# A change to a kernel

A Trainium2 kernel in raw Bass. Each change is traced through the code before it is run; then its result is given, and at the end why.

## The inputs

From the reference program:

~~~python
kernel_name = 'mk_dlrm_tower_d1_rec_r8_325c94'
~~~

The reference program's inputs, by name, type and shape:

~~~text
dense_ctx: float32 [2048, 16]
ids: int32 [2048, 40]
tbl_0: float32 [12500, 64]
tbl_1: float32 [1250, 64]
tbl_2: float32 [1250, 64]
tbl_3: float32 [125000, 64]
tbl_4: float32 [1250, 64]
tbl_5: float32 [12500, 64]
tbl_6: float32 [125000, 64]
tbl_7: float32 [1000, 64]
tbl_8: float32 [1000, 64]
tbl_9: float32 [125000, 64]
tbl_10: float32 [12500, 64]
tbl_11: float32 [1250, 64]
tbl_12: float32 [12500, 64]
tbl_13: float32 [1250, 64]
tbl_14: float32 [1000, 64]
tbl_15: float32 [1250, 64]
tbl_16: float32 [1250, 64]
tbl_17: float32 [1250, 64]
tbl_18: float32 [1250, 64]
tbl_19: float32 [1250, 64]
tbl_20: float32 [1000, 64]
tbl_21: float32 [1000, 64]
tbl_22: float32 [1250, 64]
tbl_23: float32 [1000, 64]
tbl_24: float32 [1250, 64]
tbl_25: float32 [12500, 64]
tbl_26: float32 [12500, 64]
tbl_27: float32 [1250, 64]
tbl_28: float32 [1250, 64]
tbl_29: float32 [12500, 64]
tbl_30: float32 [1250, 64]
tbl_31: float32 [1000, 64]
tbl_32: float32 [1000, 64]
tbl_33: float32 [1000, 64]
tbl_34: float32 [1000, 64]
tbl_35: float32 [1250, 64]
tbl_36: float32 [1250, 64]
tbl_37: float32 [1000, 64]
tbl_38: float32 [1000, 64]
tbl_39: float32 [1250, 64]
W_top1: float32 [796, 512]
b_top1: float32 [512]
W_top2: float32 [512, 256]
b_top2: float32 [256]
W_top3: float32 [256, 1]
L0_rec_W: float32 [780, 64, 64]
~~~

## The kernel

This version passes the check below. Parts that the changes do not touch are left out, as marked.

~~~python
import concourse.bass as bass
import concourse.mybir as mybir
import numpy as np
from contextlib import ExitStack
B, F, D, DENSE = 2048, 40, 64, 16
N1, N2 = 512, 256
P128 = 128
SIZES = (512, 512, 512, 512)
GROUPS = len(SIZES)
GB = max(SIZES)
FIRST_ROW = [sum(SIZES[:_g]) for _g in range(GROUPS)]
TILES = [_s // P128 for _s in SIZES]
PAIRS = F // 2
# ... lines 14 to 20 stand in the diff
HOT_ROWS, HOT_TILES = 125, 8
HOT_IDS, HOT_TABLES = J0, J0 + 2 * JP
# ... lines 23 to 67 stand in the diff
GROUP_UNITS = [group_units(_g) for _g in range(GROUPS)]
# ... lines 69 to 98 stand in the diff
def quads_before(a):
    if a < P_SLOTS:
        return 0
    g, x = divmod(a - P_SLOTS, A_COUNT)
    return g * QUADS + x // 2 + 1
def strip_ends(x, strip):
    if x == QUADS - 2 and A_COUNT % 2:
        return strip > 1
    return x + 1 in PART_ENDS
def unit_pairs(item):
    k = item[1]
    if item[0] == "d":
# ... lines 111 to 122 stand in the diff
    return sum(on_pool(x) for x in range(i))
def dve_sums(i):
    return i - act_sums(i) - pool_sums(i)
def v_slot(g, k):
    return 2 * J0 + k - J0 if k >= J0 else g % 2 * J0 + k
# ... lines 128 to 143 stand in the diff
        at += cols
    return place, -(-at // CHUNK)
W_PLACES = [w_layout(_g) for _g in range(min(GROUPS, 2))]
W_LOADS = [W_PLACES[min(_g, 1)][1] for _g in range(GROUPS)]
CHUNKS = [(_g, _x) for _g in range(GROUPS) for _x in range(W_LOADS[_g])]
# ... lines 149 to 155 stand in the diff
    W_LAST[w_of(_n)[0]] = _n
    W_FIRST.setdefault(w_of(_n)[0], _n)
W_CUTS, W_APART = 4, 2
# ... lines 159 to 209 stand in the diff
    for m in range(RUN_END):
        end += gathers(m) * GATHER_US
        landed[m] = end + 2.2
    owed, sums = [], []
    out, marks, count, now, due, pair = list(HOT_STEPS), [], {"main": 0, "red": 0, "mlp": 0, "ztr": 0}, HOT_US, TIES_US, JP
    issued, pool = RUN_END, end
    for at, step in enumerate(steps):
        if step[0] == "main":
            need = pair_needed(step)
            while pair <= need:
# ... lines 220 to 228 left out
                pair += 1
        if pair < issued and landed[pair] <= now and (pair < 2 * PAIRS or count["main"] >= U0[pair // PAIRS - 1] + 4):
            out.append(("tr", *divmod(pair, PAIRS)))
            now += STEP_US["tr"]
            pair += 1
# ... lines 234 to 240 stand in the diff
            pool = max(pool, now) + SUM_US
        room = int(step_us(steps[at + 1]) / 1.9) if at + 1 < len(steps) else 0
        room = max(room, 1 + int((now - due) / SPACE_US[0]) if count["main"] < RAMP_UNITS else 0)
# ... lines 244 to 250 stand in the diff
                pool, due = max(pool + GATHER_US + PAUSE_US, now), due + SPACE_US[0]
            else:
                pool = max(pool + GATHER_US, now + 1.9 * extra)
                if extra + 1 >= room:
                    due = max(now + 1.9 * extra - 1.0, due) + SPACE_US[issued // PAIRS]
# ... lines 256 to 262 left out
for _s in PE_STEPS:
    if _s[0] == "main":
        _units += 1
    elif _s[0] == "tr":
        TR_UNIT.append(_units - 0.5 + 0.0001 * len(TR_UNIT))
U_USES = [s for s in PE_STEPS if s[0] != "red"]
U_AT = {s: k for k, s in enumerate(U_USES)}
def act_order():
# ... lines 271 to 292 stand in the diff
    AX = mybir.AxisListType
    ctx = ExitStack()
    with ctx:
        def sb(name, shape, dt=fp32):
            return ctx.enter_context(nc.sbuf_tensor(name, shape, dt))
        def sem(name):
# ... lines 299 to 309 stand in the diff
        b1s = sb("b1s", [P128, N1 // P128])
        b2s = sb("b2s", [P128, N2 // P128])
        h1 = sb("h1", [P128, N1 // P128, GB])
        stage = sb("stage", [P128, STAGE_SLOTS, GB // P128, P128])
        idx = sb("idx", [P128, B // P128, F], i32)
        ident = sb("ident", [P128, P128])
        sel = sb("sel", [P128, 63])
        ranks = sb("ranks", [P128, HOT_TILES])
        rest = sb("rest", [P128, 512])
        Ups = ctx.enter_context(nc.psum_tensor("Ups", [P128, U_SLOTS, 2, 512], fp32))
        Zps = ctx.enter_context(nc.psum_tensor("Zps", [P128, 2, 512], fp32))
        idx_loaded = sem("idx_loaded")
        idx_rest = sem("idx_rest")
        rested = sem("rested")
        consts_loaded = sem("consts_loaded")
        ranks_made = sem("ranks_made")
        ids_loaded = [sem(f"ids_loaded{n}") for n in range(2)]
        ids_zeroed = sem("ids_zeroed")
        ids_spread = sem("ids_spread")
        hot_loaded = [sem(f"hot_loaded{n}") for n in range(JP)]
        hot_made = sem("hot_made")
        hot_read = sem("hot_read")
        back_done = sem("back_done")
        vn_done = sem("vn_done")
        ident_zeroed = sem("ident_zeroed")
        ident_ready = sem("ident_ready")
        sel_zeroed = sem("sel_zeroed")
# ... lines 337 to 342 stand in the diff
        main_done = sem("main_done")
        red_done = sem("red_done")
        ztr_done = sem("ztr_done")
        mlp_done = sem("mlp_done")
        mul_done = sem("mul_done")
        sums_act = sem("sums_act")
# ... lines 349 to 356 stand in the diff
        z_done = sem("z_done")
        mlp_out = sem("mlp_out")
        y_written = sem("y_written")
        block = ctx.enter_context(nc.Block())
        def wait(eng, s, value):
            if value > 0:
                eng.wait_ge(s, value)
        def natural_rows(m, t):
            g, r = divmod(m, PAIRS)
# ... lines 366 to 371 stand in the diff
                eng.wait_ge(v_done, m + 1)
            else:
# ... lines 374 to 380 stand in the diff
        def _(sp):
            sp.dma_start(idx[:, :TILES[0], :], ids[:, :TILES[0], :]).then_inc(idx_loaded, 16)
            for r in range(JP):
                j = 2 * (JP - 1 - r)
                if r < 2:
                    ends = (j, j + 2) if r == 0 else (0, j + 2)
                    sp.wait_ge(ids_zeroed, r + 1)
                    sp.dma_start(V[0:P128:32, HOT_IDS + ends[0]:HOT_IDS + ends[1], :].bitcast(i32),
                                 ids_hot[ends[0]:ends[1], :].partition_broadcast(4)).then_inc(ids_loaded[r], 16)
# ... lines 390 to 393 left out
            sp.dma_start(idx[:, TILES[0]:, :], ids[:, TILES[0]:, :]).then_inc(idx_rest, 16)
            for c, (group, load) in enumerate(CHUNKS):
                if c == W_SLOTS:
                    for dst, src in (
# ... lines 398 to 400 left out
                        (b1s[:, :], b1),
                        (b2s[:, :], b2),
                    ):
                        sp.dma_start(dst, src).then_inc(consts_loaded, 16)
                if c >= W_SLOTS:
# ... lines 406 to 414 stand in the diff
                    if c >= W_SLOTS and cut:
                        sp.wait_ge(main_done, min(W_LAST[c - W_SLOTS] + 1 + W_APART * cut, W_FIRST[c] - 8))
                    sp.dma_start(wf[:, c % W_SLOTS, at:at + CHUNK // W_CUTS],
                                 w_units[:, x * CHUNK + at:x * CHUNK + at + CHUNK // W_CUTS]
                                 ).then_inc(wf_loaded[c % W_SLOTS], 16)
            sp.wait_ge(y_written, 16 * GROUPS)
        @block.gpsimd
        def _(pool):
            pool.memset(ident[:, :], 0.0).then_inc(ident_zeroed, 1)
# ... lines 424 to 426 left out
            pool.iota(ranks[:, :], pattern=[[1, HOT_TILES]], base=0, channel_multiplier=HOT_TILES,
                      allow_small_or_imprecise_dtypes=True).then_inc(ranks_made, 1)
            pool.wait_ge(idx_loaded, 16)
            pool.wait_ge(ident_ready, 1)
# ... lines 431 to 440 stand in the diff
                    e = D >> s + 1
                    if s:
                        pool.wait_ge(halved, adds + s)
                    if s < 5:
                        pool.tensor_tensor(p[:, :, :e], p[:, :, :e], p[:, :, e:2 * e], ALU.add).then_inc(halved, 1)
                pool.tensor_tensor(zB[:, t, at:at + 4 * JP], p[:, :, 0], p[:, :, 1], ALU.add).then_inc(sums_pool, 1)
            for m in range(JP, GROUPS * PAIRS):
                g, r = divmod(m, PAIRS)
                if m == PAIRS:
# ... lines 450 to 455 stand in the diff
                        while m >= RUN_END and summed < len(POOL_SUMS) and POOL_SUMS[summed][1] <= issued:
                            row_sums(POOL_SUMS[summed][0])
                            summed += 1
                        issued += m >= RUN_END
                        mark = next(marks) if m >= RUN_END else None
                        if mark:
                            kind, count = mark
                            pool.wait_ge({"main": main_done, "red": red_done, "mlp": mlp_done}[kind], count)
# ... lines 464 to 473 left out
            for i, _ in POOL_SUMS[summed:]:
                row_sums(i)
        @block.scalar
        def _(act):
            for step in ACT_STEPS:
# ... lines 479 to 489 stand in the diff
                        last.then_inc(sums_act, 1)
                    continue
                rows = SIZES[g]
                if kind == "v":
                    slot = U_AT[("tr", g, x)] % U_SLOTS
                    act.wait_ge(tr_done, x + 1)
                    act.copy(V[:, v_slot(g, PAIRS - 1 - x), :rows], Ups[:, slot, 0, :rows]).then_inc(v_done, 1)
                elif kind == "vn":
                    slot = U_AT[("back", 0, x)] % U_SLOTS
                    at = P128 * (JP - 1 - x)
                    act.wait_ge(back_done, x + 1)
                    act.copy(VN[:, 0, :, at:at + P128],
                             Ups[:, slot, 0, :].rearrange("p (t e) -> p t e", e=P128)).then_inc(vn_done, 1)
                elif kind == "mix":
                    k, a = UNITS[x][1][1], A_INDEX[x]
                    wait_v(act, g * PAIRS + PAIRS - 1 - k)
                    wait(act, red_done, quads_before(a))
                    lo, hi = slice(0, D), slice(D, 2 * D)
# ... lines 508 to 542 stand in the diff
                        act.dma_start(y[FIRST_ROW[g]:FIRST_ROW[g] + rows, :].rearrange("(t n) o -> t (n o)", n=P128),
                                      z[0:P128:32, H2, :P128]).then_inc(y_written, 16)
        @block.vector
        def _(dve):
# ... lines 547 to 549 left out
            dve.memset(sel[:, :], 0.0).then_inc(sel_zeroed, 1)
            dve.wait_ge(sel_zeroed, 1)
            dve.memset(sel[:, 31:32], 1.0).then_inc(sel_ready, 1)
            dve.wait_ge(ranks_made, 1)
            for r in range(JP):
# ... lines 555 to 561 left out
                for x in range(HOT_TILES):
                    n = HOT_TILES * r + x
                    before, last = divmod(n - HOT_SLOTS, HOT_TILES)
                    if n >= HOT_SLOTS and last == HOT_TILES - 1:
                        dve.wait_ge(tr_done, before + 1)
                    elif n >= HOT_SLOTS:
                        dve.wait_ge(hot_read, (HOT_TILES - 1) * before + last + 1)
# ... lines 569 to 579 stand in the diff
            owed, copied = None, PAIRS
            for n in range(TOTAL):
                while copied < GROUPS * PAIRS and TR_UNIT[copied] < n:
                    g, r = divmod(copied, PAIRS)
                    slot = U_AT[("tr", g, r)] % U_SLOTS
                    dve.wait_ge(tr_done, copied + 1)
                    if r < JP:
                        dve.wait_ge(mul_done, J_LAST[g - 1] + 1)
                    elif g > 1:
                        dve.wait_ge(mul_done, U0[g - 1])
                    dve.tensor_copy(V[:, v_slot(g, PAIRS - 1 - r), :SIZES[g]], Ups[:, slot, 0, :SIZES[g]]
                                    ).then_inc(v_copied, 1)
                    copied += 1
# ... lines 593 to 599 stand in the diff
                    elif i >= 0 and on_pool(i):
                        dve.wait_ge(sums_pool, pool_sums(i + 1))
                    elif i >= 0:
# ... lines 603 to 609 stand in the diff
                    p = P[:, A_INDEX[n] % P_SLOTS, :, :rows]
                    if unit[0] == "d":
                        v = p
                        dve.wait_ge(mixed, D_AT.index(n) + 1)
                    else:
                        jp = v_slot(g, unit[2])
                        v = V[:, jp:jp + 1, :rows].to_broadcast([P128, 2, rows])
                        wait(dve, red_done, quads_before(A_INDEX[n]))
                    dve.tensor_tensor(p, Ups[:, slot, :, :rows], v, ALU.mult).then_inc(mul_done, 1)
# ... lines 619 to 631 stand in the diff
            pe.wait_ge(sel_ready, 1)
            def wait_slot(step):
                at = U_AT[step] - U_SLOTS
                if at < 0:
                    return
                kind, g, x = U_USES[at]
                if kind == "main":
                    pe.wait_ge(mul_done, x + 1)
                elif kind == "tr":
                    wait_v(pe, g * PAIRS + x)
# ... lines 642 to 648 stand in the diff
                kind, g, x = step
                size = SIZES[g]
                if kind != "red":
                    wait_slot(step)
                    slot = U_AT[step] % U_SLOTS
                if kind == "tr" and (g, x) < (0, JP):
                    j = HOT_TABLES + 2 * (JP - 1 - x)
                    pe.wait_ge(hot_loaded[x], 16 * 2)
                    for c in range(HOT_TILES):
                        n = HOT_TILES * x + c
                        pe.wait_ge(hot_made, n + 1)
                        for f in range(2):
                            last = pe.matmul(Ups[D * f:D * f + D, slot, 0, :], V[:HOT_ROWS, j + f, D * c:D * c + D],
                                             hot(n)[:, f, :], start=c == 0, stop=c == HOT_TILES - 1)
                        if c < HOT_TILES - 1:
                            last.then_inc(hot_read, 1)
                    last.then_inc(tr_done, 1)
                elif kind == "back":
                    pe.wait_ge(v_done, x + 1)
                    for t in range(TILES[0]):
                        last = pe.transpose(Ups[:, slot, 0, P128 * t:P128 * (t + 1)],
                                            V[:, v_slot(0, PAIRS - 1 - x), P128 * t:P128 * (t + 1)], ident[:, :])
                    last.then_inc(back_done, 1)
                elif kind == "tr":
                    m = g * PAIRS + x
                    pe.wait_ge(landed(m), 16 * ring_count(m))
                    for t in range(TILES[g]):
                        last = pe.transpose(Ups[:, slot, 0, P128 * t:P128 * (t + 1)], natural_rows(m, t), ident[:, :])
                    last.then_inc(tr_done, 1)
                elif kind == "main":
                    unit = UNITS[x][1]
                    k = unit[1]
                    c, at = w_of(x)
                    pe.wait_ge(wf_loaded[c % W_SLOTS], 16 * W_CUTS * (c // W_SLOTS + 1))
                    wait_v(pe, g * PAIRS + PAIRS - 1 - k)
                    for strip in range(4):
# ... lines 685 to 691 stand in the diff
                            else:
                                bank, pair = b, k
                                if unit[0] == "d":
                                    bank = int(b == strip // 2)
                                    pair = k + 2 * bank + b
                                last = pe.matmul(Ups[out, slot, bank, :size],
                                                 wf[rows, c % W_SLOTS, at + 32 * strip:at + 32 * strip + 32],
                                                 V[rows, v_slot(g, pair), :size], start=True, stop=True)
                    last.then_inc(main_done, 1)
                elif kind == "red":
                    part, at = z_part(x)
# ... lines 703 to 754 stand in the diff
                    last.then_inc(mlp_done, 1)
def kernel(**inputs):
    import concourse.bacc as bacc
    from concourse.bass_utils import run_bass_kernel_spmd
    W = np.asarray(inputs["L0_rec_W"])
    W1 = np.asarray(inputs["W_top1"])
# ... lines 761 to 763 left out
    def pair(a, b):
        i, j = min(ORDER[a], ORDER[b]), max(ORDER[a], ORDER[b])
        return first[i] + j, ORDER[a] > ORDER[b]
    wu = np.zeros((2, D, W_SETS[-1] * CHUNK), W.dtype)
    w1 = np.zeros((P128, ZT, N1), W1.dtype)
# ... lines 769 to 778 stand in the diff
                    n, swapped = pair(i, j)
                    wu[rows, :, at + D * half:at + D * half + D] = W[n].T if turned != swapped else W[n]
    for n, item in enumerate(A_ITEMS):
# ... lines 782 to 798 stand in the diff
        "w2": np.ascontiguousarray(inputs["W_top2"]),
        "b2": np.ascontiguousarray(np.asarray(inputs["b_top2"]).reshape(-1, P128).T),
        "w3": np.ascontiguousarray(np.asarray(inputs["W_top3"]).reshape(-1, P128).T),
# ... lines 802 to 812 stand in the diff
~~~

## The check

Each version is built for the chip and then run in the instruction-level simulator with its race detector on. The run must end, and the outputs must be finite and agree with the reference within bounds. A version can fail by a data race, a semaphore race, a deadlock, NaN or inf, wrong values, a read of memory that it has not written, or a refusal by the build. The simulator fills memory that was never written with NaN and refuses most reads of bytes that still belong to an earlier tile. The race detector takes semaphore waits and drains, with what follows from them, as order. Queue order serves between TensorE's matmuls and transposes, except in the row-tile case below; on another engine it does not order a compute instruction's write after an earlier compute instruction's read, whatever the distance. It also counts as data races, when nothing orders them, two engines on one PSUM bank and 32-partition quadrant, reads included; two matmuls from different row tiles of one tiling mode into one bank and quadrant; and two Pool instructions in which different Q7 cores both read or both write the same 16 partitions, the cores being counted from each operand's start partition. A wait on an engine's compute instruction covers its earlier compute instructions. Most reads of SBUF or PSUM bytes last written under another tensor's name are refused, padding included.

## Change 1, to the kernel above

~~~diff
--- before.py
+++ after.py
@@ -14,7 +14,11 @@
 JP = 4
 J0 = PAIRS - JP
 B_ROWS = 16
+LATE = 4
+C_KEYS = (15, 14, 13, 12)
+ROWS = ("b", "c")
 B_PAIRS = 2 * B_ROWS * 2 * JP
+C_PAIRS = 2 * len(C_KEYS) * 2 * LATE
 ORDER = list(range(F))
 for _a, _b in ((31, 35), (23, 36), (21, 39)):
     ORDER[_a], ORDER[_b] = _b, _a
@@ -23,45 +27,48 @@
 def row_items(k):
     last = J0 if k < B_ROWS else PAIRS
     out = [("b", k)] if k < B_ROWS else []
-    out += [("a", k, jp) for jp in range(last - 1, k, -1)]
+    out += [("a", k, jp) for jp in range(last - 1, k, -1) if not (k < LATE and jp in C_KEYS)]
     return out + ([("d", k)] if k % 4 == 0 else [])
 A_US, DVE_US, ACT_US, HOT_US = 1.33, 1.15, 3.83, 42.0
-RAMP_TO, A_LAST = 10, 8
+RAMP_TO, A_LAST, POOL_FROM, AHEAD = 10, 2, 40, 3
+def ready(item, k):
+    return k <= (AHEAD if item[0] == "c" else item[1] + AHEAD)
 def ramp_units(a_items, b_items):
     here = {k: max(HOT_US, 14.0 + 10.4 * (J0 - k)) for k in range(PAIRS)}
     out, a, i, now, act = [], 0, 0, HOT_US, HOT_US
     while a_items[a][1] >= RAMP_TO:
         a_here, b_here = here[a_items[a][1]], here[b_items[i][1]]
         if b_here <= now and act <= now + DVE_US:
-            out.append((b_items[i], True))
+            out.append((b_items[i], "A"))
             i, act, now = i + 1, max(act, now + DVE_US) + ACT_US, now + DVE_US
         elif a_here <= now:
-            out.append((a_items[a], False))
+            out.append((a_items[a], ""))
             a, now = a + 1, now + A_US
         elif b_here <= now:
-            out.append((b_items[i], False))
+            out.append((b_items[i], "D"))
             i, now = i + 1, now + 2 * DVE_US
         else:
             now = min(a_here, b_here)
     a0, i0 = a, i
     apart = (len(a_items) - A_LAST - a0) / (len(b_items) - i0)
     while a < len(a_items) or i < len(b_items):
-        if i < len(b_items) and a >= a0 + apart * (i - i0) and b_items[i][1] >= a_items[a][1]:
-            out.append((b_items[i], i % 6 != 5))
+        if i < len(b_items) and a >= a0 + apart * (i - i0) and ready(b_items[i], a_items[a][1]):
+            out.append((b_items[i], "AAAAAD"[i % 6] if i < POOL_FROM else "AAPAADAAPA"[i % 10]))
             i += 1
         else:
-            out.append((a_items[a], False))
+            out.append((a_items[a], ""))
             a += 1
     return out
 def group_units(g):
-    a_items = [item for k in reversed(range(PAIRS)) for item in row_items(k) if item[0] != "b"]
+    a_items = [item for k in reversed(range(PAIRS)) for item in row_items(k) if item[0] not in ROWS]
     b_items = [("b", k, t) for k in reversed(range(B_ROWS)) for t in range(TILES[g])]
+    b_items += [("c", k, t) for k in C_KEYS for t in range(TILES[g])]
     if g == 0:
         return [item for item, _ in ramp_units(a_items, b_items)]
     out, i = [], 0
     for a, item in enumerate(a_items):
         out.append(item)
-        while i < len(b_items) and a >= 3 + 1.86 * i:
+        while i < len(b_items) and a >= 3 + 1.32 * i:
             out.append(b_items[i])
             i += 1
     return out
@@ -69,30 +76,34 @@
 U0 = [sum(len(_u) for _u in GROUP_UNITS[:_g]) for _g in range(GROUPS + 1)]
 UNITS = [(_g, _u) for _g in range(GROUPS) for _u in GROUP_UNITS[_g]]
 TOTAL = len(UNITS)
-A_AT = [_n for _n in range(TOTAL) if UNITS[_n][1][0] != "b"]
-B_AT = [_n for _n in range(TOTAL) if UNITS[_n][1][0] == "b"]
+A_AT = [_n for _n in range(TOTAL) if UNITS[_n][1][0] not in ROWS]
+B_AT = [_n for _n in range(TOTAL) if UNITS[_n][1][0] in ROWS]
 A_INDEX = {_n: _a for _a, _n in enumerate(A_AT)}
 B_INDEX = {_n: _b for _b, _n in enumerate(B_AT)}
-A_ITEMS = [_u for _u in GROUP_UNITS[0] if _u[0] != "b"]
+A_ITEMS = [_u for _u in GROUP_UNITS[0] if _u[0] not in ROWS]
 A_COUNT = len(A_ITEMS)
 QUADS = (A_COUNT + 1) // 2
 D_AT = [_n for _n in range(TOTAL) if UNITS[_n][1][0] == "d"]
 PART = 32
-PART_ENDS = (QUADS - 2 * PART, QUADS - PART, QUADS)
-ZT = 2 * len(PART_ENDS) + 1
-ZB_TILE = ZT - 2
+PART_ENDS = (QUADS - PART, QUADS)
+ZB_TILE = 2 * len(PART_ENDS)
+ZT = ZB_TILE + 3
 H2 = ZB_TILE - 2
-DENSE_ROW = 16
-RAMP_SUMS = [_act for _u, _act in ramp_units(A_ITEMS, [_u for _u in GROUP_UNITS[0] if _u[0] == "b"]) if _u[0] == "b"]
-B0 = [sum(B_ROWS * _t for _t in TILES[:_g]) for _g in range(GROUPS + 1)]
+C_ROWS = C_PAIRS + DENSE
+RAMP_SUMS = [_by for _u, _by in ramp_units(A_ITEMS, [_u for _u in GROUP_UNITS[0] if _u[0] in ROWS]) if _u[0] in ROWS]
+B0 = [sum((B_ROWS + len(C_KEYS)) * _t for _t in TILES[:_g]) for _g in range(GROUPS + 1)]
 def z_part(q):
     part = sum(q >= end for end in PART_ENDS)
     return part, q - (PART_ENDS[part - 1] if part else 0)
 def z_place(block, half):
     part, at = z_part(block // 4)
-    if part == 0:
-        return 32 * (block % 4) + at + PART_ENDS[0] * half, 0
-    return 32 * (block % 4) + at, 2 * part - 1 + half
+    return 32 * (block % 4) + at, 2 * part + half
+def z_column(unit):
+    if unit[0] == "b":
+        return 4 * JP * (B_ROWS - 1 - unit[1])
+    return B_PAIRS + 4 * LATE * C_KEYS.index(unit[1])
+def z_columns_free(g, unit):
+    return 2 * g - (unit[0] == "b")
 def quad_units(q):
     g, x = divmod(q, QUADS)
     return [A_AT[g * A_COUNT + a] for a in range(2 * x, min(2 * x + 2, A_COUNT))]
@@ -111,12 +122,13 @@
         return [(0, 1, 2 * k, 2 * k + 1, False, 0), (0, 0, 2 * k + 2, 2 * k + 3, True, 1),
                 (1, 0, 2 * k + 4, 2 * k + 5, False, 0), (1, 1, 2 * k + 6, 2 * k + 7, True, 1)]
     return [(b, h, 2 * k + b, 2 * item[2] + h, False, b) for b in range(2) for h in range(2)]
+SUM_TURN = "AAAPAADAAAPAADAAPAAD"
+def sums_by(i):
+    return RAMP_SUMS[i] if i < len(RAMP_SUMS) else SUM_TURN[(i - len(RAMP_SUMS)) % len(SUM_TURN)]
 def on_act(i):
-    if i < len(RAMP_SUMS):
-        return RAMP_SUMS[i]
-    return i % 6 != 5
+    return sums_by(i) == "A"
 def on_pool(i):
-    return i >= len(RAMP_SUMS) and not on_act(i)
+    return sums_by(i) == "P"
 def act_sums(i):
     return sum(on_act(x) for x in range(i))
 def pool_sums(i):
@@ -128,16 +140,18 @@
 U_SLOTS, P_SLOTS, PB_SLOTS, STAGE_SLOTS = 3, 8, 3, 4
 HOT_SLOTS = P_SLOTS
 LAG = 3
-MLP_STEPS = N1 // P128 + N2 // P128 + 1
+HALF = GB // 2
+L1_STEPS, L2_STEPS = 2 * N1 // P128, 2 * N2 // P128
+MLP_STEPS = L1_STEPS + L2_STEPS + 1
 W_COLS, WB_COLS = 2 * D, 2 * JP * D
 CHUNK, W_SLOTS = 10 * W_COLS, 3
 def w_layout(g):
     at, place = 0, {}
     for unit in GROUP_UNITS[g]:
-        item = unit[:2] if unit[0] == "b" else unit
+        item = unit[:2] if unit[0] in ROWS else unit
         if item in place:
             continue
-        cols = WB_COLS if item[0] == "b" else W_COLS
+        cols = WB_COLS if item[0] in ROWS else W_COLS
         if at % CHUNK + cols > CHUNK:
             at += CHUNK - at % CHUNK
         place[item] = at
@@ -149,7 +163,7 @@
 W_SETS = [0, W_LOADS[0], W_LOADS[0] + W_LOADS[1]]
 def w_of(n):
     g, unit = UNITS[n]
-    at = W_PLACES[min(g, 1)][0][unit[:2] if unit[0] == "b" else unit]
+    at = W_PLACES[min(g, 1)][0][unit[:2] if unit[0] in ROWS else unit]
     return sum(W_LOADS[:g]) + at // CHUNK, at % CHUNK
 W_LAST, W_FIRST = {}, {}
 for _n in range(TOTAL):
@@ -159,51 +173,60 @@
 J_LAST = [max(_n for _n in range(TOTAL) if UNITS[_n][0] == _g and UNITS[_n][1][1] >= J0) for _g in range(GROUPS)]
 def gathers(m):
     return 0 if m < JP else 2 * TILES[m // PAIRS]
+STAGED = PAIRS - JP - LATE
+def kept(m):
+    return not JP <= m % PAIRS < PAIRS - LATE
 def stage_index(m):
     g, r = divmod(m, PAIRS)
-    return g * (PAIRS - JP) + r - JP
+    return g * STAGED + r - JP
 def ring_count(m):
     g, r = divmod(m, PAIRS)
-    if r < JP:
+    if kept(m):
         return sum(gathers(x * PAIRS + r) for x in range(g + 1))
     return sum(gathers(x) for x in range(m + 1)
-               if x % PAIRS >= JP and (stage_index(m) - stage_index(x)) % STAGE_SLOTS == 0)
+               if not kept(x) and (stage_index(m) - stage_index(x)) % STAGE_SLOTS == 0)
 RUN_END, TIES_US, RAMP_UNITS = JP + 4, 40.0, 60
 HOT_STEPS = [("tr", 0, 0)] + [s for _r in range(1, JP) for s in (("tr", 0, _r), ("back", 0, _r - 1))] + [("back", 0, JP - 1)]
-MLP_APART = 10
+MLP_APART, LAST_APART = 10, 14
 def red_at(q):
-    late = 1.9 if q % QUADS == PART_ENDS[0] else 0
+    late = 1 if q % QUADS == PART_ENDS[0] else 0
     return min(quad_units(q)[-1] + LAG + 0.1 + late, TOTAL - 0.4 + 0.0001 * q)
-def ztr_at(g):
-    return B_AT[B0[g + 1] - 1] + 7.2
+def b_end(g, x):
+    return B0[g + 1] - (0 if x else len(C_KEYS) * TILES[g])
+def ztr_at(g, x):
+    return B_AT[b_end(g, x) - 1] + 7.2
 def mlp_at(g, m):
     at = red_at((g + 1) * QUADS - 1)
-    return at + 0.01 * (m + 1) if g == GROUPS - 1 else int(at) + 8.6 + MLP_APART * m
+    if g == GROUPS - 1:
+        return at + 0.01 * (m + 1)
+    return int(at) + 8.6 + MLP_APART * min(m, L1_STEPS) + LAST_APART * max(m - L1_STEPS, 0)
 def pair_needed(step):
-    return step[1] * PAIRS + PAIRS - 1 - UNITS[step[2]][1][1]
+    unit = UNITS[step[2]][1]
+    return step[1] * PAIRS + PAIRS - 1 - (0 if unit[0] == "c" else unit[1])
 def mix_at(n):
     g, (_, k) = UNITS[n]
     free = quads_before(A_INDEX[n])
     return max(n - 4, TR_UNIT[g * PAIRS + PAIRS - 1 - k] + 0.31, red_at(free - 1) + 0.01 if free else 0)
 def tr_before(m):
     before = stage_index(m) - STAGE_SLOTS
-    if m % PAIRS < JP or before < 0:
+    if kept(m) or before < 0:
         return 0
-    return before // (PAIRS - JP) * PAIRS + before % (PAIRS - JP) + JP + 1
-def stage_free(m, transposed):
-    return transposed >= tr_before(m) and (m % PAIRS or m < 2 * PAIRS or transposed >= 0)
+    return before // STAGED * PAIRS + before % STAGED + JP + 1
+def room_for(m, transposed, units):
+    g, r = divmod(m, PAIRS)
+    return transposed >= tr_before(m) and (r < PAIRS - LATE or units >= U0[g])
 SUM_US = 3.0
 STEP_US = {"main": 0.885, "red": 0.885, "tr": 0.65, "ztr": 1.0}
 GATHER_US, PAUSE_US, REST_US, LAND_US = 1.25, 0.2, 0.6, 6.0
 SPACE_US = (1.5, 1.6, 1.7, 1.8)
 def step_us(step):
     if step[0] == "mlp":
-        return 6.15 if step[2] < 4 else 3.6 if step[2] < 6 else 0.7
+        return 3.08 if step[2] < L1_STEPS else 1.8 if step[2] < L1_STEPS + L2_STEPS else 0.7
     return STEP_US[step[0]]
 def schedule():
     steps = [(n, ("main", UNITS[n][0], n)) for n in range(TOTAL)]
     steps += [(red_at(q), ("red", *divmod(q, QUADS))) for q in range(GROUPS * QUADS)]
-    steps += [(ztr_at(g), ("ztr", g, 0)) for g in range(GROUPS)]
+    steps += [(ztr_at(g, x), ("ztr", g, x)) for g in range(GROUPS) for x in range(2)]
     steps += [(mlp_at(g, m), ("mlp", g, m)) for g in range(GROUPS) for m in range(MLP_STEPS)]
     steps = [s for _, s in sorted(steps, key=lambda x: x[0])]
     landed, end = {}, 5.0
@@ -234,7 +257,7 @@
         out.append(step)
         now += step_us(step)
         count[step[0]] += 1
-        if step[0] == "main" and UNITS[step[2]][1][0] == "b" and on_pool(B_INDEX[step[2]]):
+        if step[0] == "main" and UNITS[step[2]][1][0] in ROWS and on_pool(B_INDEX[step[2]]):
             owed.append((now + 2.0, B_INDEX[step[2]]))
         while owed and owed[0][0] <= now:
             sums.append((owed.pop(0)[1], len(marks)))
@@ -244,7 +267,7 @@
         if due > now + (0.9 if room > 1 else 0):
             continue
         for extra in range(max(room, 1)):
-            if issued == GROUPS * PAIRS or step[0] == "ztr" or not stage_free(issued, pair):
+            if issued == GROUPS * PAIRS or step[0] == "ztr" or not room_for(issued, pair, count["main"]):
                 break
             marks.append(None if extra else (step[0], count[step[0]]))
             if count["main"] < RAMP_UNITS:
@@ -271,22 +294,22 @@
     steps = [(TR_UNIT[m] + 0.3, ("v", 0, m)) for m in range(PAIRS)]
     steps += [(TR_UNIT[min(r + 1, JP - 1)] + 0.30005 + 0.00001 * r, ("vn", 0, r)) for r in range(JP)]
     steps += [(red_at(g * QUADS + end - 1) + 0.00001, ("z", g, p)) for g in range(GROUPS)
-              for p, end in enumerate(PART_ENDS) if p]
-    steps += [(red_at(g * QUADS + PART_ENDS[0] - 1) + 0.00001, ("z0", g, 0)) for g in range(GROUPS)]
+              for p, end in enumerate(PART_ENDS)]
     steps += [(B_AT[i] + 1.5 + 0.2 * j, ("sum", i, j)) for i in range(len(B_AT)) if on_act(i) for j in range(4 * JP)]
-    steps += [(ztr_at(g) + 0.00001, ("zb", g, 0)) for g in range(GROUPS)]
+    steps += [(ztr_at(g, x) + 0.00001, ("zb", g, x)) for g in range(GROUPS) for x in range(2)]
     steps += [(mix_at(n), ("mix", UNITS[n][0], n)) for n in D_AT]
     steps += [(mlp_at(g, m) + 0.00001, ("mlp", g, m)) for g in range(GROUPS) for m in range(MLP_STEPS)]
     return [s for _, s in sorted(steps, key=lambda x: x[0])]
 ACT_STEPS = act_order()
 Z_STEPS = [s for s in ACT_STEPS if s[0] in ("z", "zb")]
 Z_COUNT = {s: n + 1 for n, s in enumerate(Z_STEPS)}
-Z0_BEFORE = {quad_units(_g * QUADS + PART_ENDS[0] - 1)[-1] + LAG + 1: _g for _g in range(GROUPS)}
-def z0_tile(g):
-    return ZT if g % 2 else 0
 def z_tiles(step):
-    return (ZB_TILE, ZB_TILE + 1) if step[0] == "zb" else (2 * step[2] - 1, 2 * step[2])
-def build(nc, ids, ids_hot, tables, dense_t, w_units, w1, b1, w2, b2, w3, y):
+    if step[0] == "z":
+        return (2 * step[2], 2 * step[2] + 1)
+    return (ZB_TILE + 2,) if step[2] else (ZB_TILE, ZB_TILE + 1)
+def z_rows(tile):
+    return C_ROWS if tile == ZT - 1 else P128
+def build(nc, ids, ids_hot, tables, dense, w_units, w1, b1, w2, b2, w3, y):
     fp32, i32 = mybir.dt.float32, mybir.dt.int32
     ALU = mybir.AluOpType
     ACT = mybir.ActivationFunctionType
@@ -299,11 +322,12 @@
             return ctx.enter_context(nc.semaphore(name))
         V = sb("V", [P128, 2 * J0 + JP, GB])
         VN = sb("VN", [P128, 2, GB // P128, WB_COLS])
+        VL = sb("VL", [P128, GB // P128, WB_COLS])
         wf = sb("wf", [P128, W_SLOTS, CHUNK])
         P = sb("P", [P128, P_SLOTS, 2, GB])
         PB = sb("PB", [P128, PB_SLOTS, 2, WB_COLS])
-        zB = sb("zB", [P128, GB // P128, B_PAIRS])
-        z = sb("z", [P128, ZT + 1, GB])
+        zB = sb("zB", [P128, GB // P128, B_PAIRS + C_ROWS])
+        z = sb("z", [P128, ZT, GB])
         w1s = sb("w1s", [P128, ZT, N1])
         w2s = sb("w2s", [P128, N1 // P128, N2])
         w3s = sb("w3s", [P128, N2 // P128])
@@ -337,6 +361,7 @@
         sel_ready = sem("sel_ready")
         gathered = [sem(f"gathered{n}") for n in range(STAGE_SLOTS)]
         natural = [sem(f"natural{n}") for n in range(JP)]
+        late = [sem(f"late{n}") for n in range(LATE)]
         wf_loaded = [sem(f"wf_loaded{n}") for n in range(W_SLOTS)]
         dense_loaded = sem("dense_loaded")
         tr_done = sem("tr_done")
@@ -349,8 +374,6 @@
         sums_dve = sem("sums_dve")
         sums_pool = sem("sums_pool")
         halved = sem("halved")
-        z0_copied = sem("z0_copied")
-        z0_done = sem("z0_done")
         v_done = sem("v_done")
         v_copied = sem("v_copied")
         mixed = sem("mixed")
@@ -366,6 +389,9 @@
             if r < JP:
                 at = P128 * (JP - 1 - r)
                 return VN[:, g % 2, t, at:at + P128]
+            if kept(m):
+                at = P128 * (PAIRS - 1 - r)
+                return VL[:, t, at:at + P128]
             return stage[:, stage_index(m) % STAGE_SLOTS, t, :]
         def wait_v(eng, m):
             if m < PAIRS:
@@ -374,7 +400,9 @@
                 eng.wait_ge(v_copied, m - PAIRS + 1)
         def landed(m):
             r = m % PAIRS
-            return natural[r] if r < JP else gathered[stage_index(m) % STAGE_SLOTS]
+            if kept(m):
+                return natural[r] if r < JP else late[r - (PAIRS - LATE)]
+            return gathered[stage_index(m) % STAGE_SLOTS]
         def hot(n):
             return P[:HOT_ROWS, n % HOT_SLOTS, :, :]
         @block.sync
@@ -406,9 +434,10 @@
                     sp.wait_ge(main_done, W_LAST[c - W_SLOTS] + 1)
                 for g in range(GROUPS):
                     if c == w_of(J_LAST[g])[0] + 4:
-                        sp.wait_ge(z0_done, g + 1)
-                        sp.dma_start(z[DENSE_ROW:DENSE_ROW + DENSE, z0_tile(g), :SIZES[g]],
-                                     dense_t[:, FIRST_ROW[g]:FIRST_ROW[g] + SIZES[g]]).then_inc(dense_loaded, 16)
+                        t0 = FIRST_ROW[g] // P128
+                        wait(sp, ztr_done, 2 * g)
+                        sp.dma_start(zB[:, :TILES[g], B_PAIRS + C_PAIRS:], dense[:, t0:t0 + TILES[g], :]
+                                     ).then_inc(dense_loaded, 16)
                 x = W_SETS[min(group, 1)] + load
                 for cut in range(W_CUTS):
                     at = cut * CHUNK // W_CUTS
@@ -431,10 +460,10 @@
             marks, rests, issued, summed = iter(GATHER_MARKS), 0, 0, 0
             def row_sums(i):
                 n = B_AT[i]
-                g, (_, k, t) = UNITS[n]
-                at = 4 * JP * (B_ROWS - 1 - k)
+                g, unit = UNITS[n]
+                t, at = unit[2], z_column(unit)
                 pool.wait_ge(mul_done, n + 1)
-                wait(pool, ztr_done, g)
+                wait(pool, ztr_done, z_columns_free(g, unit))
                 p = PB[:, i % PB_SLOTS, :, :].rearrange("p b (j e) -> p (b j) e", e=D)
                 adds = 5 * pool_sums(i)
                 for s in range(6):
@@ -450,6 +479,8 @@
                     pool.wait_ge(idx_rest, 16)
                 if r == 0 and g > 1:
                     pool.wait_ge(mul_done, U0[g - 1])
+                if r == PAIRS - LATE and g:
+                    pool.wait_ge(mul_done, U0[g])
                 wait(pool, tr_done, tr_before(m))
                 for t in range(TILES[g]):
                     for f in range(2):
@@ -479,11 +510,11 @@
                 kind, g, x = step
                 if kind == "sum":
                     n = B_AT[g]
-                    (group, (_, k, t)), (b, j) = UNITS[n], divmod(x, 2 * JP)
-                    at = 4 * JP * (B_ROWS - 1 - k) + x
+                    (group, unit), (b, j) = UNITS[n], divmod(x, 2 * JP)
+                    t, at = unit[2], z_column(unit) + x
                     if x == 0:
                         act.wait_ge(mul_done, n + 1)
-                        wait(act, ztr_done, group)
+                        wait(act, ztr_done, z_columns_free(group, unit))
                     p = PB[:, g % PB_SLOTS, b, D * j:D * j + D]
                     last = act.activation(p, p, ACT.Copy, accum_out=zB[:, t, at:at + 1])
                     if x == 4 * JP - 1:
@@ -508,35 +539,36 @@
                     for to, b, source, at in ((hi, 0, hi, k), (lo, 0, lo, k + 1), (lo, 1, hi, k + 2), (hi, 1, lo, k + 3)):
                         last = act.copy(P[to, a % P_SLOTS, b, :rows], V[source, v_slot(g, at), :rows])
                     last.then_inc(mixed, 1)
-                elif kind == "z0":
-                    act.wait_ge(red_done, g * QUADS + PART_ENDS[0])
-                    if g > 1:
-                        act.wait_ge(mlp_done, (g - 2) * MLP_STEPS + 4)
-                    act.copy(z[:, z0_tile(g), :rows], Zps[:, 0, :rows]).then_inc(z0_copied, 1)
                 elif kind == "z":
                     act.wait_ge(red_done, g * QUADS + PART_ENDS[x])
                     if g:
-                        act.wait_ge(mlp_done, (g - 1) * MLP_STEPS + 4)
-                    if g and 2 * x - 1 == H2:
+                        act.wait_ge(mlp_done, (g - 1) * MLP_STEPS + L1_STEPS)
+                    if g and 2 * x == H2:
                         act.wait_ge(y_written, 16 * g)
-                    act.copy(z[:, 2 * x - 1:2 * x + 1, :rows], Zps[:, :, :rows]).then_inc(z_done, 1)
+                    act.copy(z[:, 2 * x:2 * x + 2, :rows], Zps[:, :, :rows]).then_inc(z_done, 1)
                 elif kind == "zb":
-                    slot = U_AT[("ztr", g, 0)] % U_SLOTS
-                    act.wait_ge(ztr_done, g + 1)
+                    slot = U_AT[("ztr", g, x)] % U_SLOTS
+                    act.wait_ge(ztr_done, 2 * g + x + 1)
                     if g:
-                        act.wait_ge(mlp_done, (g - 1) * MLP_STEPS + 4)
-                    act.copy(z[:, ZB_TILE:ZB_TILE + 2, :rows], Ups[:, slot, :, :rows]).then_inc(z_done, 1)
+                        act.wait_ge(mlp_done, (g - 1) * MLP_STEPS + L1_STEPS)
+                    if x == 0:
+                        act.copy(z[:, ZB_TILE:ZB_TILE + 2, :rows], Ups[:, slot, :, :rows]).then_inc(z_done, 1)
+                    else:
+                        act.copy(z[:C_ROWS, ZT - 1, :rows], Ups[:C_ROWS, slot, 0, :rows]).then_inc(z_done, 1)
                 else:
                     slot = U_AT[("mlp", g, x)] % U_SLOTS
-                    out = Ups[:, slot, 0, :rows]
+                    out = Ups[:, slot, 0, :HALF]
                     if g == 0 and x == 0:
                         act.wait_ge(consts_loaded, 16 * 5)
                     act.wait_ge(mlp_done, g * MLP_STEPS + x + 1)
-                    if x < 4:
-                        act.activation(h1[:, x, :rows], out, ACT.Relu, bias=b1s[:, x:x + 1]).then_inc(mlp_out, 1)
-                    elif x < 6:
-                        act.activation(z[:, H2 + x - 4, :rows], out, ACT.Relu, bias=b2s[:, x - 4:x - 3]
+                    if x < L1_STEPS:
+                        m, half = divmod(x, 2)
+                        act.activation(h1[:, m, HALF * half:HALF * half + HALF], out, ACT.Relu, bias=b1s[:, m:m + 1]
                                        ).then_inc(mlp_out, 1)
+                    elif x < L1_STEPS + L2_STEPS:
+                        m, half = divmod(x - L1_STEPS, 2)
+                        act.activation(z[:, H2 + m, HALF * half:HALF * half + HALF], out, ACT.Relu,
+                                       bias=b2s[:, m:m + 1]).then_inc(mlp_out, 1)
                     else:
                         act.copy(z[:, H2, :P128], out[:, :P128]).then_inc(mlp_out, 1)
                         act.wait_ge(mlp_out, (g + 1) * MLP_STEPS)
@@ -569,11 +601,11 @@
                     dve.tensor_scalar(hot(n), V[:HOT_ROWS, j:j + 2, :].bitcast(i32), ranks[:HOT_ROWS, x:x + 1], None,
                                       ALU.is_equal).then_inc(hot_made, 1)
             def row_sums(n):
-                g, (_, k, t) = UNITS[n]
+                g, unit = UNITS[n]
                 i = B_INDEX[n]
-                at = 4 * JP * (B_ROWS - 1 - k)
+                t, at = unit[2], z_column(unit)
                 dve.wait_ge(mul_done, n + 1)
-                wait(dve, ztr_done, g)
+                wait(dve, ztr_done, z_columns_free(g, unit))
                 dve.tensor_reduce(zB[:, t, at:at + 4 * JP],
                                   PB[:, i % PB_SLOTS, :, :].rearrange("p b (j e) -> p (b j) e", e=D), AX.X, ALU.add
                                   ).then_inc(sums_dve, 1)
@@ -593,7 +625,7 @@
                 g, unit = UNITS[n]
                 rows, slot, k = SIZES[g], U_AT[("main", g, n)] % U_SLOTS, unit[1]
                 dve.wait_ge(main_done, n + 1)
-                if unit[0] == "b":
+                if unit[0] in ROWS:
                     i = B_INDEX[n] - PB_SLOTS
                     if i >= 0 and on_act(i):
                         dve.wait_ge(sums_act, act_sums(i + 1))
@@ -603,7 +635,8 @@
                         dve.wait_ge(sums_dve, dve_sums(i + 1))
                     if B_INDEX[n] == 0:
                         dve.wait_ge(vn_done, JP)
-                    v = VN[:, g % 2, unit[2]:unit[2] + 1, :].to_broadcast([P128, 2, WB_COLS])
+                    v = VN[:, g % 2, unit[2]:unit[2] + 1, :] if unit[0] == "b" else VL[:, unit[2]:unit[2] + 1, :]
+                    v = v.to_broadcast([P128, 2, WB_COLS])
                     dve.tensor_tensor(PB[:, B_INDEX[n] % PB_SLOTS, :, :], Ups[:, slot, :, :], v, ALU.mult
                                       ).then_inc(mul_done, 1)
                 else:
@@ -619,13 +652,8 @@
                 if owed is not None:
                     row_sums(owed)
                 owed = None
-                if unit[0] == "b" and not on_act(B_INDEX[n]) and not on_pool(B_INDEX[n]):
+                if unit[0] in ROWS and not on_act(B_INDEX[n]) and not on_pool(B_INDEX[n]):
                     owed = n
-                if n in Z0_BEFORE:
-                    g = Z0_BEFORE[n]
-                    z0 = z[:, z0_tile(g), :SIZES[g]]
-                    dve.wait_ge(z0_copied, g + 1)
-                    dve.tensor_tensor(z0, Zps[:, 1, :SIZES[g]], z0, ALU.add).then_inc(z0_done, 1)
         @block.tensor
         def _(pe):
             pe.wait_ge(ident_ready, 1)
@@ -642,7 +670,7 @@
                 elif kind == "back":
                     pe.wait_ge(vn_done, x + 1)
                 elif kind == "ztr":
-                    pe.wait_ge(z_done, Z_COUNT[("zb", g, 0)])
+                    pe.wait_ge(z_done, Z_COUNT[("zb", g, x)])
                 else:
                     pe.wait_ge(mlp_out, g * MLP_STEPS + x + 1)
             for step in PE_STEPS:
@@ -685,7 +713,7 @@
                         out = slice(32 * strip, 32 * strip + 32)
                         for b in range(2):
                             rows = slice(D * b, D * b + D)
-                            if unit[0] == "b":
+                            if unit[0] in ROWS:
                                 r0 = P128 * unit[2] + 32 * strip
                                 last = pe.matmul(Ups[out, slot, b, :], V[rows, v_slot(g, k), r0:r0 + 32],
                                                  wf[rows, c % W_SLOTS, at:at + WB_COLS], start=True, stop=True)
@@ -703,52 +731,56 @@
                     units = quad_units(g * QUADS + x)
                     pe.wait_ge(mul_done, units[-1] + 1)
                     if at == 0:
-                        if part == 1:
-                            pe.wait_ge(z0_done, g + 1)
-                        else:
-                            copied = ("z", g, part - 1) if part else ("z", g - 1, len(PART_ENDS) - 1)
-                            wait(pe, z_done, Z_COUNT.get(copied, 0))
+                        copied = ("z", g, part - 1) if part else ("z", g - 1, len(PART_ENDS) - 1)
+                        wait(pe, z_done, Z_COUNT.get(copied, 0))
                     for strip in range(2 * len(units)):
                         a = A_INDEX[units[strip // 2]]
                         out = slice(32 * strip, 32 * strip + 32)
                         for h in range(2):
                             rows = slice(D * h, D * h + D)
-                            to = at if part else at + PART_ENDS[0] * h
-                            last = pe.matmul(Zps[out, h, :size], sel[rows, 31 - to:63 - to],
+                            last = pe.matmul(Zps[out, h, :size], sel[rows, 31 - at:63 - at],
                                              P[rows, a % P_SLOTS, strip % 2, :size],
                                              start=at == 0, stop=strip_ends(x, strip))
                     last.then_inc(red_done, 1)
                 elif kind == "ztr":
-                    pe.wait_ge(sums_act, act_sums(B0[g + 1]))
-                    pe.wait_ge(sums_dve, dve_sums(B0[g + 1]))
-                    wait(pe, sums_pool, pool_sums(B0[g + 1]))
-                    for h in range(2):
+                    end = b_end(g, x)
+                    pe.wait_ge(sums_act, act_sums(end))
+                    pe.wait_ge(sums_dve, dve_sums(end))
+                    wait(pe, sums_pool, pool_sums(end))
+                    if x:
+                        pe.wait_ge(dense_loaded, 16 * (g + 1))
+                    for h in range(1 if x else 2):
+                        at, rows = (B_PAIRS, C_ROWS) if x else (P128 * h, P128)
                         for t in range(TILES[g]):
-                            last = pe.transpose(Ups[:, slot, h, P128 * t:P128 * (t + 1)],
-                                                zB[:, t, P128 * h:P128 * (h + 1)], ident[:, :])
+                            last = pe.transpose(Ups[:rows, slot, h, P128 * t:P128 * (t + 1)],
+                                                zB[:, t, at:at + rows], ident[:, :])
                     last.then_inc(ztr_done, 1)
-                elif x < 4:
+                elif x < L1_STEPS:
+                    m, half = divmod(x, 2)
+                    cols = slice(HALF * half, HALF * half + HALF)
                     if x == 0:
                         pe.wait_ge(consts_loaded, 16 * 5)
-                        pe.wait_ge(dense_loaded, 16 * (g + 1))
                     ready = [s for s in Z_STEPS if s[1] == g]
-                    tiles = [(None, z0_tile(g))] + [(s, k) for s in ready for k in z_tiles(s)]
+                    tiles = [(s, k) for s in ready for k in z_tiles(s)]
                     for n, (s, k) in enumerate(tiles):
-                        if x == 0 and s:
+                        rows = z_rows(k)
+                        if x == 0:
                             pe.wait_ge(z_done, Z_COUNT[s])
-                        last = pe.matmul(Ups[:, slot, 0, :size], w1s[:, k % ZT, P128 * x:P128 * (x + 1)], z[:, k, :size],
-                                         start=n == 0, stop=n == ZT - 1)
+                        last = pe.matmul(Ups[:, slot, 0, :HALF], w1s[:rows, k, P128 * m:P128 * (m + 1)],
+                                         z[:rows, k, cols], start=n == 0, stop=n == ZT - 1)
                     last.then_inc(mlp_done, 1)
-                elif x < 6:
+                elif x < L1_STEPS + L2_STEPS:
+                    m, half = divmod(x - L1_STEPS, 2)
+                    cols = slice(HALF * half, HALF * half + HALF)
                     for k in range(4):
-                        if x == 4:
-                            pe.wait_ge(mlp_out, g * MLP_STEPS + k + 1)
-                        last = pe.matmul(Ups[:, slot, 0, :size], w2s[:, k, P128 * (x - 4):P128 * (x - 3)],
-                                         h1[:, k, :size], start=k == 0, stop=k == 3)
+                        if m == 0:
+                            pe.wait_ge(mlp_out, g * MLP_STEPS + 2 * k + half + 1)
+                        last = pe.matmul(Ups[:, slot, 0, :HALF], w2s[:, k, P128 * m:P128 * (m + 1)],
+                                         h1[:, k, cols], start=k == 0, stop=k == 3)
                     last.then_inc(mlp_done, 1)
                 else:
                     for k in range(2):
-                        pe.wait_ge(mlp_out, g * MLP_STEPS + 5 + k)
+                        pe.wait_ge(mlp_out, g * MLP_STEPS + L1_STEPS + 2 * k + 2)
                         for t in range(TILES[g]):
                             last = pe.matmul(Ups[32 * t:32 * t + 1, slot, 0, :P128], w3s[:, k:k + 1],
                                              z[:, H2 + k, P128 * t:P128 * (t + 1)], start=k == 0, stop=k == 1)
@@ -769,10 +801,10 @@
     for g, (places, _) in enumerate(W_PLACES):
         for item, at in places.items():
             at += W_SETS[g] * CHUNK
-            if item[0] == "b":
+            if item[0] in ROWS:
                 for b in range(2):
                     for j in range(2 * JP):
-                        n, swapped = pair(2 * item[1] + b, 2 * J0 + j)
+                        n, swapped = pair(2 * item[1] + b, j + 2 * J0 if item[0] == "b" else j)
                         wu[b, :, at + D * j:at + D * j + D] = W[n].T if swapped else W[n]
             else:
                 for _, half, i, j, turned, rows in unit_pairs(item):
@@ -782,17 +814,19 @@
         for block, half, i, j, _, _ in unit_pairs(item):
             row, tile = z_place(2 * n + block, half)
             w1[row, tile] = W1[pair(i, j)[0]]
-    for k in range(B_ROWS):
+    for unit in [("b", k) for k in range(B_ROWS)] + [("c", k) for k in C_KEYS]:
         for b in range(2):
             for j in range(2 * JP):
-                at = 4 * JP * (B_ROWS - 1 - k) + 2 * JP * b + j
-                w1[at % P128, ZB_TILE + at // P128] = W1[pair(2 * k + b, 2 * J0 + j)[0]]
+                at = z_column(unit) + 2 * JP * b + j
+                n = pair(2 * unit[1] + b, j + 2 * J0 if unit[0] == "b" else j)[0]
+                w1[at % P128, ZB_TILE + at // P128] = W1[n]
     pairs = F * (F - 1) // 2
-    w1[DENSE_ROW:DENSE_ROW + DENSE, 0] = W1[pairs:]
+    w1[C_PAIRS:C_ROWS, ZT - 1] = W1[pairs:]
     arrays = {
         "ids_hot": np.ascontiguousarray(np.asarray(inputs["ids"])[:GB, ORDER[2 * J0:]].T),
         "ids": np.ascontiguousarray(np.asarray(inputs["ids"]).reshape(B // P128, P128, F).transpose(1, 0, 2)),
-        "dense_t": np.ascontiguousarray(np.asarray(inputs["dense_ctx"]).T),
+        "dense": np.ascontiguousarray(
+            np.asarray(inputs["dense_ctx"]).reshape(B // P128, P128, DENSE).transpose(1, 0, 2)),
         "w_units": wu.reshape(P128, W_SETS[-1] * CHUNK),
         "w1": w1,
         "b1": np.ascontiguousarray(np.asarray(inputs["b_top1"]).reshape(-1, P128).T),
@@ -802,11 +836,11 @@
     }
     for f in range(F):
         arrays[f"tbl_{f}"] = np.ascontiguousarray(inputs[f"tbl_{f}"])
-    nc = bacc.Bacc("TRN2", target_bir_lowering=False, num_devices=1)
+    nc = bacc.Bacc("TRN2", target_bir_lowering=False, num_devices=1, dynamic_dma_scratch_size=8192)
     t = {k: nc.dram_tensor(k, a.shape, mybir.dt.from_np(a.dtype), kind="ExternalInput").ap()
          for k, a in arrays.items()}
     y = nc.dram_tensor("y", [B, 1], mybir.dt.float32, kind="ExternalOutput").ap()
-    build(nc, t["ids"], t["ids_hot"], [t[f"tbl_{f}"] for f in range(F)], t["dense_t"], t["w_units"], t["w1"], t["b1"],
+    build(nc, t["ids"], t["ids_hot"], [t[f"tbl_{f}"] for f in range(F)], t["dense"], t["w_units"], t["w1"], t["b1"],
           t["w2"], t["b2"], t["w3"], y)
     r = run_bass_kernel_spmd(nc, [arrays], core_ids=[0])
     return r.results[0]["y"]
~~~

### Trace

**Step 1. The hunks, in order.**
- Constants: LATE, C_KEYS, C_PAIRS.
- `row_items` drops (k<4, jp in 12..15). `ramp_units` and `group_units` gain "c" units; the pace goes from 1.86 to 1.32.
- Index tables: PART_ENDS now has two parts. ZB_TILE, ZT, C_ROWS, B0, `z_place` and `z_column` change.
- Sums: `sums_by` shares them among A, P and D.
- MLP: 8 + 4 steps on half columns, then 1 last step.
- Staging: `kept` and VL with the `late` semaphores.
- Schedule: two `ztr` steps per group at `ztr_at(g, x)`; `mlp_at` is respaced.
- ACT order: z0 is removed and zb has two steps.
- SBUF: VL is new, zB is wider, z is one tile smaller; the DMA scratch is set to 8192.
- sync: dense goes into zB.
- gpsimd, scalar, vector and tensor bodies follow suit. Host: wu, w1 and dense.

**Step 2. Counts.** PAIRS = 20, JP = 4, J0 = 16. The `a` items for k<16 were 120, for k≥16 six, and there are five `d` items: 131. Sixteen are removed, so A_COUNT = 115 and QUADS = 58. PART_ENDS = (26, 58), ZB_TILE = 4, ZT = 7, H2 = 2, C_ROWS = 64 + 16 = 80. Each group has 64 "b" and 16 "c" units, so 195 units in all.

**Step 3. Does SBUF still hold everything?** Bytes per partition:
- V 73728, VN 16384, VL 8192, wf 15360, P 32768, PB 12288.
- zB 4·336·4 = 5376, z 14336, w1s 14336, w2s 4096.
- w3s, b1s and b2s 32, h1 8192, stage 8192, idx 2560.
- ident 512, sel 252, ranks 32, rest 2048.

The total is 218684. The active size is 229376, and less a scratch of 8192 it is 221184. About 2500 bytes stay free, more than the small tensors' padding. PSUM is 6 + 2 banks, unchanged.

**Step 4. Can `ramp_units` index past `a_items`?** The ramp consumes the 23 `a` items with k≥10. The target for the last b/c item is below 115 − 2 = 113, and at a=113 the key is k=0, so `ready` holds for every item. All 80 are out before a reaches 115. No index error.

**Step 5. Z accumulation.** Quad 0 and quad 26 have at = 0, so `start=at == 0`. Strips end at x=25 and x=57, and at x=56 for strips 2 and 3, because 115 is odd and quad 57 has one unit. `sel[rows, 31 - at:63 - at]` stays in 0..63. Part 0 fills 26 rows of each strip and writes zeros in the other six; w1 is zero there. The refill of Zps waits `z_done` of the part before. This agrees with `z_place`.

**Step 6. The "c" values.** VL columns are 128·pair + 64·f, that is j = 2·pair + f. The host uses `pair(2k+b, j)`, with positions 24..31 of `ORDER` against 0..7, so `swapped` is true and W.T is stored, the orientation the product needs. Sums land at 256 + 16·index + 8b + j, and w1 rows follow the same formula. Dense goes to zB columns 320..335 and w1 rows 64..79. The transpose takes `zB[:, t, 256:336]` to `Ups[:80, ...]`, and the matmul reads `w1s[:80]` and `z[:80]`. Every row read is written.

**Step 7. Who orders VL?** `pair_needed` returns the group's last pair for "c", so all transposes stand in the PE stream before a "c" main, and each waits `landed(m)`. DVE waits `main_done`, and so comes after the gathers. The refill waits `pool.wait_ge(mul_done, U0[g])`, after all readers of the earlier group. The ordering is held at both ends.

**Step 8. zB reuse.** A "b" sum of group g waits `ztr_done` 2g−1, a "c" sum 2g, and dense 2g. The first transpose reads columns 0..255 and the second 256..335. Each wait covers exactly the reader of its columns.

**Step 9. Do the PE steps come in a possible order?** The question is whether `ztr` x=1 always precedes the group's first MLP step, since that step does `pe.wait_ge(z_done, Z_COUNT[s])` for every z step of the group, ("zb", g, 1) included.

Group 1: the last "c" has i=79 and needs a ≥ 3 + 1.32·79 = 107.28, so it follows a=108. Its offset in the group is 109 + 79 = 188 of 195. `ztr_at(1, 1)` is then U0[2] − 7 + 7.2 = U0[2] + 0.2. `mlp_at(1, 0)` is int(U0[2] + 2.1) + 8.6 = U0[2] + 10.6. The order is right. Group 0 ends its last "c" near a=112, which gives about U0[1] + 3.2 against U0[1] + 10.6, also right.

Group 3: the last "c" is at TOTAL − 7, so `ztr_at(3, 1)` = TOTAL + 0.2. `red_at(231)` is min(TOTAL + 2.1, TOTAL − 0.4 + 0.0231) = TOTAL − 0.3769. For the last group `return at + 0.01 * (m + 1)` gives `mlp_at(3, 0)` = TOTAL − 0.3669 and `mlp_at(3, 12)` = TOTAL − 0.2469. All thirteen MLP steps therefore sort before ("ztr", 3, 1).

**Step 10. Could something else move it?** `steps = [s for _, s in sorted(...)]` fixes the order, and the printed loop does `out.append(step)` as it comes. Lines 220 to 228 and 256 to 262 are left out; the printed lines show no re-sort. Before the change, the last "b" followed a=121 of 131, at TOTAL − 10, and its ztr stood at TOTAL − 2.8, ahead of the MLP. The denser pace and the shorter `a` list removed that margin.

**Step 11. Follow it on the engines.** PE reaches ("mlp", 3, 0) and waits `z_done` for z(3,0), zb(3,0), z(3,1) and zb(3,1). ACT's key for zb(3,1) is TOTAL + 0.20001, behind its own mlp(3, x) steps. ACT stops at mlp(3, 0), waiting for `mlp_done`, which PE has not raised. Even without that, zb(3,1) waits `ztr_done` 8, which only the PE step behind the blocked one raises. Nothing else increments `z_done` or `ztr_done`. The wait is never met.

**Step 12. Remaining places.** The group-g z copy of part 0 waits for eight L1 steps of group g−1. They end near offset 81 of the group and the copy is due near 91, so no cycle is there. The dense DMA's wait on `ztr_done` 2g is met about 0.2 to 3 units into group g, before chunk J_LAST+4 is needed. The A/P/D waits on PB slots count the same `sums_by` as the incrementing engines.

**Step 13. Weighing.** Space, values and memory ordering come out consistent in the printed lines. The order of the last group's second z transpose against its MLP is a certain cycle on every schedule, reached at the end of the run. The forecast is a hang: PE waits for `z_done` from a transpose that stands later in its own stream.

Verdict before the run: it deadlocks (chance of passing: 4 in 100).

### Result

The version deadlocked.

~~~text
DeadlockException: Deadlock detected!
simulate(): machine quiescent with 52 timeline(s) still parked — deadlock:
  core 0 I-22544: parked on SemWait { wait: SyncWait { sync_type: semaphore, id: 150, ant_name: Some("z_done"), wait_mode: sem_ge_imm, wait_value: Some(16), wait_reg: None }, receive_overhead_ns: 29 }
  core 0 I-22649: parked on SemWait { wait: SyncWait { sync_type: semaphore, id: 152, ant_name: Some("y_written"), wait_mode: sem_ge_imm, wait_value: Some(64), wait_reg: None }, receive_overhead_ns: 0 }
  core 0 I-22659: parked on SemWait { wait: SyncWait { sync_type: semaphore, id: 97, ant_name: Some("barrier_Pool_Activation_PE_DVE_SP_release"), wait_mode: sem_ge_imm, wait_value: Some(1), wait_reg: None }, receive_overhead_ns: 11 }
[cut]
~~~

## Trying a fix

Steps 9 to 11 found it: I-22544 waits `z_done` for 16, the fourth z copy of group 3, zb(3,1), whose transpose sorts at TOTAL + 0.2, behind `mlp_at(3, 0)`. I-22649 only awaits `y_written`. `ztr_at` must stay ahead of the last MLP; a cap leaves other groups alone.

~~~diff
--- before.py
+++ after.py
@@ -195,5 +195,5 @@
     return B0[g + 1] - (0 if x else len(C_KEYS) * TILES[g])
 def ztr_at(g, x):
-    return B_AT[b_end(g, x) - 1] + 7.2
+    return min(B_AT[b_end(g, x) - 1] + 7.2, TOTAL - 0.4)
 def mlp_at(g, m):
     at = red_at((g + 1) * QUADS - 1)
~~~

The cap puts ztr(3,1) after main TOTAL - 1 and before the MLP on PE, and zb(3,1) likewise on ACT. The last row sums have ACT keys up to TOTAL - 2.5, so they stand earlier, and no sum needs the last reds. `Z_COUNT` and the slots follow the new order. No space changes. A race hidden behind the hang remains the main risk. Chance of passing: 84 in 100.

The patched version passed the check.

The run confirms that the cycle was the fault and shows none hidden behind it; the patched version was not run on a chip. The patch cures it. In PE's list, the last two `red` steps now stand behind ("ztr", 3, 1). The forecast's "up to TOTAL - 2.5" is a bound: unit i = 319 is "D" in `SUM_TURN`, so the last ACT sum, i = 318, ends at TOTAL - 5.5.

## Why change 1 failed

The rule is the code's: a wait cannot be met by an increment that stands later in the waiter's own stream. PE is in order, and its step list comes from a sort on keys, so the keys alone must keep each transpose ahead of the MLP that needs it. Before the change the single ztr lay at TOTAL - 2.8. A chip would hang too: the Trainium skill's page "Debugging Trainium Hangs" names unsatisfiable semaphore waits as a cause.

The trace in hindsight. Steps 9 and 11 decided it: the key comparison, then the wait that only a later PE step could meet.

Step 7 is false in "each waits `landed(m)`": the first JP = 4 transposes of group 0 wait for `hot_loaded` and `hot_made`. The transposes that read VL do wait for `landed(m)`, so its conclusion about VL stands.

Step 10 rested on left-out lines for the absence of a re-sort, and step 7 on the partly left-out `pair <= need` loop. The deadlock, and its end once one key was capped, fit the order step 10 assumed. Step 10 is wrong to blame the denser pace for the lost margin: the last b/c unit now follows a = 108 instead of 121, which is 13 earlier, and it is the `a` list, 16 items shorter, that leaves 6 units after it instead of 9. The run of the patched version raised no objection to the space, values, VL and zB ordering judged sound in steps 3 to 8.

To carry over. When a change to pacing or unit counts moves the keys from which an in-order engine's step list is sorted, recompute the last group's keys, caps included, and check that each producing step still sorts before the step that waits for its result.
